# A change to a kernel

A Trainium2 kernel in raw Bass. Each change is traced through the code before it is run; then its result is given, and at the end why.

## The inputs

From the reference program:

~~~python
kernel_name = 'mk_decoder_preln_d1_seqx_r4_104d21'
~~~

The reference program's inputs, by name, type and shape:

~~~text
x: float32 [8, 512, 256]
ctx_1024: float32 [8, 512, 256]
mask_BxSxS2_ik1: int32 [8, 512, 512]
L0_attn_ln_g: float32 [256]
L0_attn_ln_b: float32 [256]
L0_attn_w_qkvb: float32 [256, 1024]
L0_attn_b_qkvb: float32 [1024]
L0_attn_w_out: float32 [256, 256]
L0_attn_b_out: float32 [256]
L0_xattn_gamma: float32 [256]
L0_xattn_beta: float32 [256]
L0_ffn_ln_g: float32 [256]
L0_ffn_ln_b: float32 [256]
L0_ffn_w1: float32 [1024, 256]
L0_ffn_w2: float32 [256, 1024]
~~~

## The kernel

This version passes the check below. Parts that the changes do not touch are left out, as marked.

~~~python
import math
from contextlib import ExitStack
import numpy as np
import concourse.bass as bass
from concourse import mybir
F32 = mybir.dt.float32
BF16 = mybir.dt.bfloat16
I32 = mybir.dt.int32
ALU = mybir.AluOpType
ACT = mybir.ActivationFunctionType
AX = mybir.AxisListType
P = 128
B, S, D = 8, 512, 256
NH, HD = 16, 16
NW = S // P
NT = B * NW
DC = D // P
FF = 1024
FC = FF // P
CT = 16
NCK = S // CT
CW = NH * CT
CONSTS = 16
SEED = float(0x5F3759DF)
# ... lines 25 to 27 left out
NORM_EPS = 1e-6
NEG = -9000000000000000.0
ROUND = 12582912.0
# ... lines 31 to 44 left out
ORDER = [(0, 0), (0, 1), (0, 2), (1, 0), (1, 1), (1, 2), (0, 3), (1, 3)] + [(b, w) for b in range(2, B) for w in range(NW)]
# ... lines 46 to 76 left out
class Chain:
    def __init__(self, engine, sem):
        self.engine, self.sem, self.k = engine, sem, 0
    def issue(self, instruction):
        self.k += 1
        instruction.then_inc(self.sem, 1)
        return self.k
    def need(self, place):
        self.engine.wait_ge(self.sem, place)
    def __call__(self, instruction):
        self.need(self.issue(instruction))
    def restart(self):
        self.engine.sem_clear(self.sem)
        self.k = 0
def decoder(nc, x, ctx, mask, ln_g, ln_b, w_qkvb, b_qkvb, w_out, b_out, x_gamma, x_beta,
# ... lines 92 to 95 left out
    def everywhere(v):
        return v.rearrange("(a n) -> a n", a=1).broadcast_to([P, v.shape[0]])
    with ExitStack() as stack:
        def sb(name, shape, dt=F32):
            return stack.enter_context(nc.sbuf_tensor(name, shape, dt))
        def sem(name):
            return stack.enter_context(nc.semaphore(name))
        xs = sb("xs", [P, NT, D])
        ident = sb("ident", [P, P])
        ident_b = sb("ident_b", [P, P], BF16)
        ones = sb("ones", [P, P])
        stats = sb("stats", [P, NT, 6])
        mean = sb("mean", [P, NT])
        factors = sb("factors", [P, 2, NT])
        rstd, scale1 = factors[:, 0, :], factors[:, 1, :]
        shift1 = sb("shift1", [P, NT])
        tmp = [sb(f"tmp{k}", [P, NT]) for k in range(4)]
        scrap = [sb(f"scrap{k}", [P, D], BF16)[:, :] for k in range(2)]
# ... lines 114 to 120 stand in the diff
        gam = sb("gam", [P, 2])
        wabs = sb("wabs", [P, 8])
        wsum = sb("wsum", [P, 2])
        rgam = sb("rgam", [P, 2])
        columns = sb("columns", [P, 6 * DC])
        lng_s, lnb_s, bcol = columns[:, 0:DC], columns[:, DC:2 * DC], columns[:, 2 * DC:6 * DC]
        floors = sb("floors", [P, 2, 2])
        xn = [sb(f"xn{k}", [P, D]) for k in range(2)]
        nT = [sb(f"nT{k}", [P, DC, P]) for k in range(2)]
        parity = sb("parity", [P, 2])
        nparity = sb("nparity", [P, 2])
        ARENA = NT * FF
        arena = sb("arena", [P, ARENA])
        at = [0]
        def take(n):
            at[0] += n
            assert at[0] <= ARENA
            return arena[:, at[0] - n:at[0]]
        y = arena[:, ARENA - NT * D:ARENA].rearrange("p (n d) -> p n d", n=NT)
        xc = y
        ctx_s = [take(NW * D).rearrange("p (k n) -> p k n", k=NW) for _ in range(2)]
        mask_s = [take(NW * S).bitcast(I32).rearrange("p (w n) -> p w n", w=NW) for _ in range(2)]
# ... lines 143 to 145 left out
        cbuf = take(NH * 48)
        sq = take(CW)
        betas_at = at[0]
        beta = [take(CW) for _ in range(4)]
        attn = [take(NH * P) for _ in range(2)]
        PR = take(1920)
        third = at[0]
        G1, G2, G3, G4 = take(1024), take(512), take(512), take(128)
        prod = take(1024)
        red = take(128)
        assert at[0] - third >= NW * (D + S)
        sexp_flat, kexp_flat, wq_flat = take(NH * P), take(NH // 2 * P), take(DC * 4 * D)
        sexp = sexp_flat.rearrange("p (h n) -> p h n", h=NH)
        kexp = kexp_flat.rearrange("p (b n) -> p b n", b=NH // 2)
        wq_s = wq_flat.rearrange("p (c n) -> p c n", c=DC)
# ... lines 161 to 166 stand in the diff
            mask_s.append(arena[:, m0:m0 + NW * S].bitcast(I32).rearrange("p (w n) -> p w n", w=NW))
        ctxT = [wq_flat[:, k * DC * S:(k + 1) * DC * S].rearrange("p (c n) -> p c n", c=DC) for k in range(2)]
        vector_rows = PR[0:6 * DC, 0:P]
# ... lines 170 to 174 left out
        xg_s, xb_s, fg_s, fb_s = (sexp_flat[:, k * D:(k + 1) * D] for k in range(4))
        at[0] = 0
        gT = take(NT * FF)
        g = gT.rearrange("p (n f) -> p n f", n=NT)
        WORK = 7900
        work = sb("work", [P, WORK])
# ... lines 181 to 187 left out
        wo_s = take_work(DC * D).rearrange("p (c n) -> p c n", c=DC)
# ... lines 189 to 191 left out
        ust = take_work(2 * D).rearrange("p (e n) -> p e n", e=2)
        oT = take_work(CW)
        upd = take_work(CW)
        rn_wide = take_work(CW)
        nrm = [take_work(NH) for _ in range(3)]
# ... lines 197 to 251 left out
        ps = [stack.enter_context(nc.psum_tensor(f"ps{k}", [P, 512], F32)) for k in range(4)]
# ... lines 253 to 256 left out
        psO = [psX[:, 0:D], psY[:, 0:D]]
        tok_ps = [ps[3], psX, psY]
        psS, psR = ps[3], [psX, psY]
        (consts, dve, pool_own, tern_ready, tern_T, tern_out, abs_ready, abs_sum,
         stat_ready, biases_ready, factors_ready, rounded, bounded, x_sums) = [sem(n) for n in (
             "consts dve pool_own tern_ready tern_T tern_out abs_ready abs_sum "
             "stat_ready biases_ready factors_ready rounded bounded x_sums").split()]
        w_in, vec_in, vec_T, vec_ready, wo_in, wraw_in, const_in = (
            sem(n) for n in "w_in vec_in vec_T vec_ready wo_in wraw_in const_in".split())
        x_in = [sem(f"x_in{k}") for k in range(len(X_GROUPS))]
        xs_in = [sem(f"xs_in{k}") for k in range(4)]
        (u_done, ut_ready, pre1, pre2, prod1, prod2, sexp_dve, kt_ready, rn_ready, k_ready, c_ready, x_done) = [
            sem(n) for n in ("u_done ut_ready pre1 pre2 prod1 prod2 sexp_dve kt_ready rn_ready k_ready c_ready "
                             "x_done").split()]
        (sexp_act, upd_out, ust_ready, kexp_ready, att_out, kraw_ready, oT_ready, dq_ready, beta_ready, nT_ready, qe_ready,
         xn_ready, xr_ready) = [sem(n) for n in (
             "sexp_act upd_out ust_ready kexp_ready att_out kraw_ready oT_ready dq_ready beta_ready nT_ready qe_ready "
             "xn_ready xr_ready").split()]
        (s_mm, uT_mm, g1_mm, g2_mm, ret_mm, rn_T, att_mm, k_mm, q_mm, beta_mm, n_mm, o_mm, w_mm, xn_T) = [
            sem(n) for n in ("s_mm uT_mm g1_mm g2_mm ret_mm rn_T att_mm k_mm q_mm beta_mm n_mm o_mm w_mm "
                             "xn_T").split()]
        att_masked, xb_ready, seeded, half_masked, pool_chain = (sem(n) for n in "att_masked xb_ready seeded half_masked pool_chain".split())
        ctx_in = [sem(f"ctx_in{k}") for k in range(4)]
        (ctx_T, ctxT_ready, q_ready, q_T, qT_ready, logit_mm, logit_ready, prob_ready,
         prob_T, probT_ready, pv_ready, y_ready) = [sem(n) for n in (
             "ctx_T ctxT_ready q_ready q_T qT_ready logit_mm logit_ready prob_ready "
             "prob_T probT_ready pv_ready y_ready").split()]
        (hq_ready, hq_T, hqT_ready, up_mm, act_own, gabs,
         gr_ready, gc_ready, ga_ready, gd_ready, down_mm, out_ready, stored) = [sem(n) for n in (
# ... lines 286 to 291 stand in the diff
         h_ready, h_last, habs_ready, cand_taken) = [sem(n) for n in (
             "means_known squares_known q_known yn_known hn_known hn_ready xbeta_ready y_scaled x2_ready h_scaled "
             "h_ready h_last habs_ready cand_taken").split()]
        found = sem("found")
        part = [sem(f"part{k}") for k in range(2)]
        whole = [sem(f"whole{k}") for k in range(2)]
        slow_part = [sem(f"slow_part{k}") for k in range(2)]
        slow_whole = [sem(f"slow_whole{k}") for k in range(2)]
        slow_own = [sem(f"slow_own{k}") for k in range(2)]
        scale_ready = [sem(f"scale_ready{k}") for k in range(2)]
        C = 2
        block = stack.enter_context(nc.Block())
        def query_bank(n):
            return psG[:, 0:D]
        def logit_bank(n):
            return (ps[1][:, :], psG[:, 512:1024], ps[0][:, :])[n % 3]
        def prob_bank(n):
            return 3 - n % 2
        def context_bank(b, c):
            return ((ps[3][:, :], psG[:, 512:1024]), (ps[2][:, :], psX[:, :]))[b][c]
        piece_bank = psG[:, D:2 * D]
        def flat(ap):
            return ap.rearrange("p a n -> p (a n)")
        def turned_norms_bank(m):
            return psS if m < 2 else ps[1]
        def wraw_piece(p):
            return flat(wraw[p // 4])[:, p % 4 * 512:p % 4 * 512 + 512]
        def load_x(engine, k, b):
            first, last = X_GROUPS[k]
            rows = x[b:b + 1, first * CT:last * CT, :].rearrange("a (n t) d -> t (a n) d", t=CT)
            engine.dma_start(xc[b * CT:(b + 1) * CT, first:last, :], rows).then_inc(x_in[k], 16)
        @block.sync
        def _(sp):
# ... lines 325 to 340 left out
            for j in range(NCK):
# ... lines 342 to 346 left out
                if j == NCK - 2:
                    sp.wait_ge(ret_mm, NCK)
                    for t, vec in ((xg_s, x_gamma), (xb_s, x_beta), (fg_s, f_g), (fb_s, f_b)):
                        sp.dma_start(t[:, :], everywhere(vec)).then_inc(const_in, 16)
                if j == NCK - 1:
                    sp.wait_ge(u_done, NCK)
                    context(2)
                sp.wait_ge(x_done, j + 1)
                for b in range(B):
                    sp.dma_start(xs[c * CT:(c + 1) * CT, w * B + b, :], xc[b * CT:(b + 1) * CT, j, :]).then_inc(xs_in[w], 16)
            sp.wait_ge(o_mm, NCK)
# ... lines 358 to 368 left out
        def _(pool):
            G = nc.gpsimd
            G.memset(ident[:, :], 0.0).then_inc(pool_own, 1)
            G.memset(block16[:, :], -1.0).then_inc(pool_own, 1)
            G.memset(ones[:, :], 1.0).then_inc(consts, 1)
            pool.wait_ge(pool_own, 2)
            blocks = block16[:, :].rearrange("p (h i) -> p h i", h=NH // DC)
            G.affine_select(out=blocks, in_=blocks, compare_op=ALU.is_ge, fill=0.0, base=0,
                            pattern=[[-HD, NH // DC], [0, HD]], channel_multiplier=1).then_inc(pool_own, 1)
            pool.wait_ge(pool_own, 3)
            G.affine_select(out=blocks, in_=blocks, compare_op=ALU.is_ge, fill=0.0, base=HD - 1,
                            pattern=[[HD, NH // DC], [0, HD]], channel_multiplier=-1).then_inc(consts, 1)
            G.affine_select(out=ident[:, :], in_=ident[:, :], compare_op=ALU.not_equal, fill=1.0,
                            base=0, pattern=[[-1, P]], channel_multiplier=1).then_inc(consts, 1)
            pool.wait_ge(consts, 3)
            G.tensor_copy(ident_b[:, :], ident[:, :]).then_inc(consts, 1)
            G.memset(cbuf, 0.0).then_inc(consts, 1)
            for k in range(5):
                G.memset(padded[:, 2 * k, :], 0.0).then_inc(consts, 1)
            G.memset(kexp.rearrange("p b n -> p (b n)"), 0.0).then_inc(consts, 1)
            G.memset(sexp.rearrange("p h n -> p (h n)"), 0.0).then_inc(consts, 1)
            G.memset(ust.rearrange("p e n -> p (e n)"), 0.0).then_inc(consts, 1)
            G.memset(G3, 0.0).then_inc(consts, 1)
            pool.wait_ge(consts, 14)
            g3 = G3.rearrange("p (q t s) -> p q t s", t=2, s=4)
            for t in range(2):
                G.memset(g3[:, :, t, 2 + t], 1.0).then_inc(consts, 1)
            def mask_attention(j):
                pool.wait_ge(att_out, 4 * (j + 1))
                keys = attn[j % 2].rearrange("p (h t) -> p h t", h=NH)
                G.affine_select(out=keys, in_=keys, compare_op=ALU.is_ge, fill=0.0, base=0,
                                pattern=[[0, NH], [1, P]], channel_multiplier=-1).then_inc(half_masked, 1)
                pool.wait_ge(half_masked, j + 1)
                pairs = attn[j % 2].rearrange("p (h b t) -> p h b t", h=NH, t=CT)
                G.affine_select(out=pairs, in_=pairs, compare_op=ALU.is_ge, fill=0.0, base=0,
                                pattern=[[0, NH], [-CT, B], [0, CT]], channel_multiplier=1).then_inc(att_masked, 1)
# ... lines 405 to 420 stand in the diff
                G.tensor_scalar(t, t, ROUND + 1.0, ROUND - 1.0, ALU.min, ALU.max).then_inc(bounded, 1)
            def row_norms(w):
# ... lines 423 to 429 stand in the diff
                key_norms(m)
            pool.wait_ge(wo_in, 32)
            for j in range(NCK):
                pool.wait_ge(u_done, j + 1)
# ... lines 434 to 439 stand in the diff
                    row_norms(ROW_NORMS_AT[j])
# ... lines 441 to 446 stand in the diff
                pool.wait_ge(q_ready, n + 1)
                G.tensor_tensor(xs[:, i, :], xs[:, i, :], xb_s, ALU.add).then_inc(xbeta_ready, 1)
            def attended_added(n):
# ... lines 450 to 453 left out
                G.tensor_tensor(y[:, i, :], y[:, i, :], xg_s, ALU.mult).then_inc(y_scaled, 1)
                pool.wait_ge(y_scaled, n + 1)
                G.tensor_tensor(xs[:, i, :], xs[:, i, :], y[:, i, :], ALU.add).then_inc(x2_ready, 1)
            def hidden_scaled(n):
# ... lines 458 to 460 left out
                G.tensor_tensor(t, t, fg_s, ALU.mult).then_inc(h_scaled, 1)
                pool.wait_ge(h_scaled, n + 1)
                G.tensor_tensor(t, t, fb_s, ALU.add).then_inc(h_ready, 1)
            pool.wait_ge(const_in, 64)
            def roots(first, end, root, gain, floor, shift, ready):
                own(G.tensor_scalar(root[:, first:end], s2[:, first:end], gain, floor, ALU.mult, ALU.add))
                own(G.tensor_tensor(root[:, first:end], root[:, first:end], half[:, 0:end - first], ALU.pow))
                own(G.tensor_scalar(s1[:, first:end], s1[:, first:end], -1.0, None, ALU.mult))
                G.tensor_tensor(shift[:, first:end], s1[:, first:end], root[:, first:end], ALU.mult).then_inc(ready, 1)
            def last_roots():
                pool.wait_ge(last_moments, 1)
                roots(3 * B, NT, qr, 1.0, LN_EPS, qs, last_known)
# ... lines 473 to 493 left out
            def quantised(i):
                t = absb[i % 2][:, :]
                pool.wait_ge(hq_ready, i - 1)
                G.tensor_scalar(t, flat(y[:, 4 * i:4 * i + 4, :]), sq_s[:, 0:1], 127.0, ALU.mult, ALU.min).then_inc(hs_ready, 1)
                pool.wait_ge(hs_ready, i - 1)
                G.tensor_scalar(t, t, -128.0, ROUND, ALU.max, ALU.add).then_inc(hr_ready, 1)
# ... lines 500 to 503 left out
        def _(act):
            A = nc.scalar
            def state(j):
                act.wait_ge(s_mm, j)
                for r in range(2, 4):
                    rows = slice(32 * r, 32 * r + 32)
                    for e in range(2):
                        cols = slice(32 * r + HD * e, 32 * r + HD * e + HD)
                        last = A.activation(sexp[rows, :, cols],
                                            psS[rows, :].rearrange("p (h n) -> p h n", n=32)[:, :, HD * e:HD * e + HD],
                                            ACT.Copy, scale=nparity[rows, e:e + 1])
                last.then_inc(sexp_act, 1)
            def updates_out(j):
                act.wait_ge(u_done, j + 1)
                act.wait_ge(uT_mm, j)
                A.activation(upd.rearrange("p (h t) -> p h t", t=CT),
                             cbuf.rearrange("p (h s) -> p h s", s=48)[:, :, 0:CT], ACT.Copy).then_inc(upd_out, 1)
            def updates_turned(j):
                act.wait_ge(uT_mm, j + 1)
                act.wait_ge(o_mm, j)
                for e in range(2):
                    last = A.activation(ust[:, e, :].rearrange("p (h e d) -> p e h d", e=2, d=HD)[:, e],
                                        ps[0][:, 0:D].rearrange("p (h e d) -> p e h d", e=2, d=HD)[:, e], ACT.Copy)
                last.then_inc(ust_ready, 1)
            def keys_spread(j):
                act.wait_ge(kt_ready, j + 1)
                act.wait_ge(s_mm, j)
                for r in range(4):
                    rows = slice(32 * r, 32 * r + 32)
                    last = A.activation(kexp[rows, :, 32 * r:32 * r + 32],
                                        kt[rows, :].rearrange("p (b n) -> p b n", n=32), ACT.Copy)
                last.then_inc(kexp_ready, 1)
            def attention_out(j, r):
# ... lines 537 to 539 left out
                A.activation(attn[j % 2][:, r * 512:(r + 1) * 512], ps[(2, 0)[r % 2]][:, :], ACT.Copy).then_inc(att_out, 1)
            def keys(m):
                act.wait_ge(k_mm, m + 1)
                act.wait_ge(n_mm, m)
                for f in range(DC):
                    A.activation(kq[m % 4][:, f * P:(f + 1) * P], ps[1][:, f * P:(f + 1) * P], ACT.Identity,
                                 bias=bcol[:, DC + f:DC + f + 1])
# ... lines 547 to 552 stand in the diff
                A.activation(oT.rearrange("p (h t) -> p h t", t=CT),
                             psR[j % 2][:, :].rearrange("p (h k t) -> p h k t", k=2, t=CT)[:, :, 1], ACT.Copy, scale=-1.0).then_inc(oT_ready, 1)
            def queries(m):
                act.wait_ge(q_mm, m + 1)
                for f in range(DC):
                    last = A.activation(kq[m % 4][:, CW + f * P:CW + (f + 1) * P], ps[2][:, f * P:(f + 1) * P], ACT.Identity,
                                        bias=bcol[:, f:f + 1])
                last.then_inc(dq_ready, 1)
            def betas(m):
                act.wait_ge(beta_mm, m + 1)
                for f in range(DC):
                    last = A.activation(beta[m % 4][:, f * P:(f + 1) * P], ps[0][:, f * P:(f + 1) * P], ACT.Sigmoid,
                                        bias=bcol[:, 3 * DC + f:3 * DC + f + 1])
                last.then_inc(beta_ready, 1)
            def scaled_by_feature(m):
                act.wait_ge(xn_T, m + 1)
                for c in range(DC):
                    last = A.activation(nT[m % 4][:, c, :], ps[0][:, c * P:(c + 1) * P], ACT.Identity,
                                        bias=lnb_s[:, c:c + 1], scale=lng_s[:, c:c + 1])
                last.then_inc(nT_ready, 1)
            def queries_by_parity(j):
                act.wait_ge(att_mm, 4 * j)
                act.wait_ge(dq_ready, j + 1)
                for e in range(2):
                    last = A.activation(qe[:, :, e, :], kq[j % 4][:, CW:2 * CW].rearrange("p (f t) -> p f t", f=DC),
                                        ACT.Copy, scale=nparity[:, e:e + 1])
                last.then_inc(qe_ready, 1)
            def normed_x(i):
# ... lines 581 to 583 left out
                A.activation(xn[i % 2][:, :], xc[:, i, :], ACT.Identity,
                             bias=mean[:, i:i + 1], scale=scale1[:, i:i + 1]).then_inc(xn_ready, 1)
            def residual(j):
                act.wait_ge(xn_ready, j + 1)
                A.activation(xc[:, j, :], xc[:, j, :], ACT.Identity,
                             bias=shift1[:, j:j + 1], scale=rstd[:, j:j + 1]).then_inc(xr_ready, 1)
# ... lines 590 to 631 left out
            def weights_turned(q):
                act.wait_ge(tern_T, q + 1)
                if q < 2:
                    A.activation(w1t[:, q, :], ps[q][:, :].bitcast(BF16), ACT.Copy).then_inc(tern_out, 1)
                else:
                    A.activation(flat(w2t[:, 4 * (q - 2):4 * (q - 2) + 4, :]), psT[q - 2].bitcast(BF16), ACT.Copy).then_inc(tern_out, 1)
            def row_sums(i):
# ... lines 639 to 642 left out
                A.activation(scrap[i % 2], xs[:, i, :], ACT.Copy, accum_out=s1[:, i:i + 1]).then_inc(act_own, 1)
            def row_means(w):
                act.wait_ge(act_own, (w + 1) * B)
                A.activation(qs[:, w * B:(w + 1) * B], s1[:, w * B:(w + 1) * B], ACT.Copy, scale=-1.0 / D).then_inc(means_known, 1)
# ... lines 647 to 674 left out
            def context_whole(b, c):
                act.wait_ge(ctx_T, DC * b + c + 1)
                A.activation(ctxT[b][:, c, :], context_bank(b, c), ACT.Copy).then_inc(ctxT_ready, 1)
            def context_piece(b, p):
# ... lines 679 to 681 left out
                A.activation(ctxT[b % 2][:, p // 2, p % 2 * D:p % 2 * D + D], piece_bank, ACT.Copy).then_inc(ctxT_ready, 1)
            def query(n):
# ... lines 684 to 691 left out
                A.activation(xn[n % 2][:, :], xs[:, i, :], ACT.Identity, bias=qs[:, i:i + 1],
                             scale=qr[:, i:i + 1]).then_inc(q_ready, 1)
            def query_turned(n):
# ... lines 695 to 697 left out
                A.activation(flat(nT[n % 2][:, :, :]), query_bank(n), ACT.Copy, scale=-1.0 / math.sqrt(D)).then_inc(qT_ready, 1)
# ... lines 699 to 704 left out
            def probabilities_turned(n):
# ... lines 706 to 708 left out
                A.activation(probT[n % 2], ps[prob_bank(n)][:, :], ACT.Copy).then_inc(probT_ready, 1)
            def attended_normed(n):
# ... lines 711 to 713 left out
                A.activation(y[:, i, :], y[:, i, :], ACT.Identity, bias=shift1[:, n:n + 1],
                             scale=rstd[:, n:n + 1]).then_inc(yn_ready, 1)
            def hidden_normed(n):
# ... lines 717 to 719 left out
                A.activation(y[:, i, :], xs[:, i, :], ACT.Identity, bias=shift1[:, n:n + 1],
                             scale=scale1[:, n:n + 1]).then_inc(hn_ready, 1)
# ... lines 722 to 730 left out
            def exists(i):
                return 0 <= i < NCK
# ... lines 733 to 743 left out
            for m in range(3):
                queries(m)
                betas(m)
# ... lines 747 to 754 stand in the diff
            act.wait_ge(biases_ready, 1)
            act.wait_ge(consts, CONSTS)
            for j in range(NCK + 1):
                m = j + 3
                if j >= 1 and exists(j):
                    state(j)
                if exists(j - 1):
                    updates_out(j - 1)
                if exists(j):
                    queries_by_parity(j)
                    if j < NCK - 1:
                        keys_spread(j)
                if exists(j - 1):
                    updates_turned(j - 1)
                if j == NCK:
# ... lines 770 to 773 left out
                if exists(j):
                    attention_out(j, 0)
                    attention_out(j, 1)
                if exists(m + 2):
                    normed_x(m + 2)
                if exists(j):
# ... lines 780 to 782 left out
                if exists(j):
                    early_work(j)
                    early_stats(j)
                if exists(j - 1):
                    outputs_turned(j - 1)
                if exists(m):
# ... lines 789 to 794 stand in the diff
                    query(0)
                    query(1)
                    context_whole(0, 0)
# ... lines 798 to 825 left out
            def quantised(i):
# ... lines 827 to 829 left out
                A.activation(hq[i % 2][:, :], absb[i % 2][:, :], ACT.Copy, bias=-ROUND).then_inc(hq_ready, 1)
            def turned(i):
# ... lines 832 to 834 left out
                A.activation(hqT[i % 2][:, :], psT[i % 2].bitcast(BF16), ACT.Copy).then_inc(hqT_ready, 1)
            def gelu(i, f):
                n = i * FC + f
                act.wait_ge(up_mm, n + 1)
                A.activation(gT[:, n * 512:(n + 1) * 512], ps[n % 3][:, :], ACT.Gelu, scale=deq[:, 0:1]).then_inc(gabs, 1)
# ... lines 840 to 854 left out
            A.activation(two_g, two, ACT.Gelu, scale=deq[:, 0:1]).then_inc(cand_ready, 1)
            def scaled(u):
                A.activation(gT[:, u * FF:(u + 1) * FF], gT[:, u * FF:(u + 1) * FF], ACT.Copy,
                             scale=sq_s[:, 1:2], bias=ROUND).then_inc(gr_ready, 1)
# ... lines 859 to 871 left out
        def _(v):
            V = nc.vector
            own = Chain(v, dve)
            v.sem_inc(out_ready, C)
            T = [t[:, 0:NT] for t in tmp]
# ... lines 877 to 898 left out
            def input_sums(k):
                n0, n1 = X_GROUPS[k]
                a, b, c, e = (stats[:, n0:n1, i] for i in (1, 4, 2, 5))
                total, apart, squares = columns_of(k, *T[0:3])
# ... lines 903 to 913 left out
            def input_seed(k, squares):
                t, f = root_of(k), columns_of(k, factors)[0]
                for e, (by, floor) in enumerate(((1.0, LN_EPS), (1.0 + LN_EPS, LN_EPS * LN_EPS))):
                    if k == 0:
                        own.issue(V.scalar_tensor_tensor(t[:, e, :], squares, by / D, floors[:, e, :], ALU.mult, ALU.add))
                    else:
                        own.issue(V.tensor_scalar(t[:, e, :], squares, by / D, floor, ALU.mult, ALU.add))
# ... lines 921 to 939 left out
            def late_inputs(k, slots):
                v.wait_ge(x_sums, 7 * slots)
                total, squares = columns_of(k, mean, rstd)
                input_seed(k, squares)
                input_cubic(k)
                input_newton(k)
# ... lines 946 to 951 stand in the diff
            C16 = cbuf.rearrange("p (h s) -> p h s", s=48)[:, :, 0:CT]
            g1 = G1.rearrange("p (h t s) -> p h t s", t=8, s=8)
            g2 = G2.rearrange("p (q t s) -> p q t s", t=4, s=4)
            g3 = G3.rearrange("p (q t s) -> p q t s", t=2, s=4)
            def solve(j, between):
                g2h = G2.rearrange("p (h a n) -> p h a n", a=2, n=16)
                g3h = G3.rearrange("p (h a n) -> p h a n", a=4, n=8)
                g4h = G4.rearrange("p (h a) -> p h a", a=8)
                for t in range(1, CT):
                    if t % 4 == 3:
                        continue
                    if t % 2:
                        own(V.tensor_tensor(red[:, 0:NH], g4h[:, :, t // 2], C16[:, :, t - 1], ALU.mult))
                        own(V.tensor_tensor(C16[:, :, t], C16[:, :, t], red[:, 0:NH], ALU.add))
                    elif t % 4 == 2:
                        a = t // 4
                        part = prod[:, 0:NH * 8].rearrange("p (h t s) -> p h t s", t=2, s=4)
                        own(V.tensor_tensor(part, g3h[:, :, a].rearrange("p h (t s) -> p h t s", s=4),
                                            C16[:, :, 4 * a:4 * a + 4].rearrange("p h (a s) -> p h a s", a=1).broadcast_to([P, NH, 2, 4]),
                                            ALU.mult))
                        last = V.tensor_reduce(C16[:, :, t:t + 2], part, AX.X, ALU.add)
                        if t == CT - 2:
                            last.then_inc(u_done, 1)
                            v.wait_ge(u_done, j + 1)
                        else:
                            own(last)
                    else:
                        n, a = (8, 0) if t == 8 else (4, t // 8)
                        src = g1 if n == 8 else g2h[:, :, a].rearrange("p h (t s) -> p h t s", s=4)
                        part = prod[:, 0:NH * n * n].rearrange("p (h t s) -> p h t s", t=n, s=n)
                        sums = red[:, 0:NH * n].rearrange("p (h t) -> p h t", t=n)
                        own(V.tensor_tensor(part, src,
                                            C16[:, :, t - n:t].rearrange("p h (a s) -> p h a s", a=1).broadcast_to([P, NH, n, n]),
                                            ALU.mult))
                        own(V.tensor_reduce(sums, part, AX.X, ALU.add))
                        own(V.tensor_tensor(C16[:, :, t:t + n], C16[:, :, t:t + n], sums, ALU.add))
                    for work_on, m in between.get(t, ()):
                        work_on(m)
            def keys_normed(m):
# ... lines 991 to 1006 left out
            def scale_near(m):
# ... lines 1008 to 1019 left out
                folded = red[:, 0:2 * NH * 4].rearrange("p (q s) -> p q s", s=2)
                own(V.tensor_tensor(folded, g3[:, :, 0, 0:2],
                                    G4.rearrange("p (q a b) -> p q a b", a=2, b=1)[:, :, 1].broadcast_to([P, NH * 4, 2]), ALU.mult))
                own.issue(V.tensor_tensor(g3[:, :, 1, 0:2], g3[:, :, 1, 0:2], folded, ALU.add))
            def far_products(m):
# ... lines 1025 to 1029 left out
            def near_products(m):
# ... lines 1031 to 1037 left out
            def state(j):
                v.wait_ge(s_mm, j)
                v.wait_ge(ret_mm, j)
                for r in range(2):
                    rows = slice(32 * r, 32 * r + 32)
                    last = V.tensor_tensor(sexp[rows, :, 32 * r:32 * r + 32], psS[rows, :].rearrange("p (h n) -> p h n", n=32),
# ... lines 1044 to 1059 stand in the diff
            def start_chunk(m):
                v.wait_ge(ret_mm, m + 1)
                v.wait_ge(upd_out, m)
                for f in range(DC):
                    heads = slice(f * B, (f + 1) * B)
                    last = V.scalar_tensor_tensor(C16[:, heads],
                                                  psR[m % 2][:, :].rearrange("p (h k t) -> p h k t", k=2, t=CT)[:, heads, 0],
                                                  bcol[:, 2 * DC + f:2 * DC + f + 1],
# ... lines 1068 to 1077 stand in the diff
                last.then_inc(known, 1)
            def last_stats():
                v.wait_ge(xs_in[3], 16 * B * 8)
# ... lines 1081 to 1125 left out
            def exists(i):
                return 0 <= i < NCK
# ... lines 1128 to 1137 left out
            V.tensor_copy(columns[:, :], ps[2][:, 0:6 * DC]).then_inc(vec_ready, 1)
            v.wait_ge(vec_ready, 1)
            v.wait_ge(consts, CONSTS)
            heads_of = ident[:, :].rearrange("p (h e d) -> p e h d", e=2, d=HD)
            for e in range(2):
                own(V.tensor_reduce(parity[:, e:e + 1], heads_of[:, e], AX.XY, ALU.add))
# ... lines 1144 to 1156 stand in the diff
            scale_far(0)
            keys_turned(0)
            scale_near(0)
# ... lines 1160 to 1166 stand in the diff
                if exists(j) and j < NCK - 1:
                    updates_turned(j)
                if exists(j + 1):
                    scale_far(j + 1)
                if j == NCK:
                    masked(0)
                    masked(1)
# ... lines 1174 to 1187 stand in the diff
                    scale_near(j + 1)
                if exists(j + 2):
                    far_products(j + 2)
                if exists(j + 2):
                    near_products(j + 2)
                if exists(j + 1):
# ... lines 1194 to 1457 left out
        def _(pe):
            M = nc.tensor
            def ternary_sums():
                pe.wait_ge(abs_ready, 8)
                pe.wait_ge(kraw_ready, 15)
                M.matmul(ps[1][:, 32:40], ones[:, :], wabs[:, :], start=True, stop=True).then_inc(abs_sum, 1)
# ... lines 1464 to 1480 left out
            def updates_turned(j):
                pe.wait_ge(upd_out, j + 1)
                pe.wait_ge(att_out, 4 * (j + 1))
                pe.wait_ge(beta_ready, min(j + 4, NCK))
                pe.wait_ge(nT_ready, min(j + 5, NCK))
# ... lines 1486 to 1493 left out
            def far_gram(m, f):
                pe.wait_ge(prod1, m + 1)
                pe.wait_ge(pre2, m)
                M.matmul(psG[:, f * 512:(f + 1) * 512], block16[:, :], PR[:, f * 512:(f + 1) * 512],
                         start=True, stop=True).then_inc(g1_mm, 1)
            def retrieval(m):
# ... lines 1500 to 1506 left out
                for h in range(NH):
                    a, b = 1 if h == 0 else 0, 2 if h == NH - 1 else 3
# ... lines 1509 to 1511 left out
            def norms_turned(m):
                pe.wait_ge(rn_ready, m + 1)
                pe.wait_ge(k_ready, m)
                if m == 14:
                    pe.wait_ge(factors_ready, 1)
                for f in range(DC):
                    last = M.transpose(turned_norms_bank(m)[:, f * P:(f + 1) * P], rn_wide[:, f * P:(f + 1) * P], ident[:, :])
                last.then_inc(rn_T, 1)
            def attention(j, r):
# ... lines 1521 to 1527 stand in the diff
                    pe.wait_ge(att_out, 4 * j + r - 1)
                rows = slice(32 * r, 32 * r + 32)
                for f in range(DC):
                    last = M.matmul(ps[(2, 0)[r % 2]][:, f * 2 * P:(f + 1) * 2 * P], kq[j % 4][rows, f * P:(f + 1) * P],
                                    qe[rows, f].rearrange("p e t -> p (e t)"), start=True, stop=True)
                last.then_inc(att_mm, 1)
            def project(out, m, s, sem):
                for f in range(DC):
                    first = s * D + f * P
# ... lines 1537 to 1539 left out
                last.then_inc(sem, 1)
            def queries(m):
                pe.wait_ge(dq_ready, m)
                pe.wait_ge(nT_ready, m + 1)
                project(ps[2], m, 0, q_mm)
            def betas(m):
                project(ps[0], m, 3, beta_mm)
            def keys(m):
                pe.wait_ge(seeded, m)
                if m >= 3:
                    pe.wait_ge(k_ready, m)
                project(ps[1], m, 1, k_mm)
            def values(m):
                into = psR[m % 2][:, :].rearrange("p (f b k t) -> p f k b t", f=DC, k=2, t=CT)
                for f in range(DC):
                    first = 2 * D + f * P
# ... lines 1556 to 1560 left out
            def key_sums(m):
                pe.wait_ge(kraw_ready, m + 1)
                pick = block16[:, :].rearrange("p (h d) -> p h d", d=HD)[:, :, 0]
                for f in range(DC):
                    last = M.matmul(ps[1][:, f * B:(f + 1) * B], sq[:, f * P:(f + 1) * P], pick, start=True, stop=True)
                last.then_inc(n_mm, 1)
            def outputs(j):
# ... lines 1568 to 1576 stand in the diff
                                            attn[j % 2][:, at_:at_ + P].rearrange("p (b t) -> p b t", t=CT),
                                            start=False, stop=True, skip_group_check=True)
                last.then_inc(o_mm, 1)
            def mixed(j, m):
                if m < NCK:
                    pe.wait_ge(dq_ready, m + 1)
# ... lines 1583 to 1589 stand in the diff
            def turn(m):
                pe.wait_ge(xn_ready, m + 1)
                pe.wait_ge(beta_ready, m)
                for c in range(DC):
                    last = M.transpose(ps[0][:, c * P:(c + 1) * P], xn[m % 2][:, c * P:(c + 1) * P], ident[:, :])
                last.then_inc(xn_T, 1)
            def context_whole(b, c):
                pe.wait_ge(ctx_in[b], 32)
# ... lines 1598 to 1604 stand in the diff
            def context_piece(b, p):
                pe.wait_ge(ctx_in[b % 4], 32 * (b // 4 + 1))
                pe.wait_ge(ctxT_ready, PIECES[b] + p)
# ... lines 1608 to 1619 left out
            def logits(n):
                b, _ = ORDER[n]
                pe.wait_ge(ctxT_ready, PIECES[b + 1])
                pe.wait_ge(qT_ready, n + 1)
                if n == 0:
                    pe.wait_ge(k_ready, NCK)
                elif n == 2:
                    pe.wait_ge(ust_ready, NCK)
                elif n >= 3:
                    pe.wait_ge(logit_ready, n - 2)
                for c in range(DC):
                    last = M.matmul(logit_bank(n), nT[n % 2][:, c, :], ctxT[b % 2][:, c, :], start=c == 0, stop=c == DC - 1)
                last.then_inc(logit_mm, 1)
# ... lines 1633 to 1639 stand in the diff
                    last = M.transpose(ps[prob_bank(n)][:, u * P:(u + 1) * P], prob[n % 2][:, u * P:(u + 1) * P], ident[:, :])
                last.then_inc(prob_T, 1)
            def attend(n):
                b, _ = ORDER[n]
# ... lines 1644 to 1650 left out
            def exists(i):
                return 0 <= i < NCK
            pe.wait_ge(consts, 1)
            for _ in range(30):
# ... lines 1655 to 1657 left out
            M.transpose(ps[2][:, 0:6 * DC], vector_rows, ident[0:6 * DC, 0:6 * DC]).then_inc(vec_T, 1)
# ... lines 1659 to 1669 left out
            norms_turned(0)
            turn(2)
            values(0)
            far_gram(0, 0)
            far_gram(0, 1)
# ... lines 1675 to 1677 left out
            norms_turned(1)
# ... lines 1679 to 1683 left out
            for j in range(NCK + 1):
                m = j + 3
                if exists(j - 1):
                    if j - 1 < NCK - 1:
                        state(j - 1)
                if j >= 1 and exists(j):
                    near_gram(j)
                    retrieval(j)
                if exists(j - 1):
                    updates_turned(j - 1)
                if j == NCK:
                    logits(1)
                    query(2)
# ... lines 1697 to 1715 stand in the diff
                    if j == 0:
                        norms_turned(2)
                    pe.wait_ge(att_out, 4 * j + 4)
# ... lines 1719 to 1722 left out
                if exists(j - 1):
                    mixed(j - 1, m)
                if exists(j + 1) and j >= 1:
# ... lines 1726 to 1730 left out
                if exists(m):
                    key_sums(m)
                if exists(m + 1):
                    turn(m + 1)
                if j == NCK - 1:
# ... lines 1736 to 1806 left out
            def up_by_token(i, f):
                n, r, half = i * FC + f, f // 2, f % 2
# ... lines 1809 to 1854 left out
~~~

## The check

Each version is built for the chip and then run in the instruction-level simulator with its race detector on. The run must end, and the outputs must be finite and agree with the reference within bounds. A version can fail by a data race, a semaphore race, a deadlock, NaN or inf, wrong values, a read of memory that it has not written, or a refusal by the build. The simulator fills memory that was never written with NaN and refuses most reads of bytes that still belong to an earlier tile. The race detector takes semaphore waits and drains, with what follows from them, as order. Queue order serves between TensorE's matmuls and transposes, except in the row-tile case below; on another engine it does not order a compute instruction's write after an earlier compute instruction's read, whatever the distance. It also counts as data races, when nothing orders them, two engines on one PSUM bank and 32-partition quadrant, reads included; two matmuls from different row tiles of one tiling mode into one bank and quadrant; and two Pool instructions in which different Q7 cores both read or both write the same 16 partitions, the cores being counted from each operand's start partition. A wait on an engine's compute instruction covers its earlier compute instructions. Most reads of SBUF or PSUM bytes last written under another tensor's name are refused, padding included.

## Change 1, to the kernel above

~~~diff
--- before.py
+++ after.py
@@ -114,7 +114,7 @@
         sums_of = sb("sums_of", [P, 4, NT])
         qr, qs, s1, s2 = (sums_of[:, k, :] for k in range(4))
         variances, newton = sums_of[:, 0:2, :], sums_of[:, 2:4, :]
-        half = sb("half", [P, B])[:, :]
+        half = sb("half", [P, NH])[:, :]
         w1q = sb("w1q", [P, FC, D], BF16)
         w2q = sb("w2q", [P, DC, FF], BF16)
         w2t = w1q
@@ -161,6 +161,7 @@
         bb_s = take(D)
         block16 = take(P)
         nT += [take(D).rearrange("p (c t) -> p c t", c=DC) for _ in range(2)]
+        mixed_s = take(D)
         assert at[0] <= ARENA - NT * D, at[0]
         for c0, m0 in ((third, third + NW * D), (betas_at, betas_at + 4 * CW + NH * P)):
             ctx_s.append(arena[:, c0:c0 + NW * D].rearrange("p (k n) -> p k n", k=NW))
@@ -286,6 +287,7 @@
              "hq_ready hq_T hqT_ready up_mm act_own gabs "
              "gr_ready gc_ready ga_ready gd_ready down_mm out_ready stored").split()]
         yn_ready, hr_ready, hs_ready, tok_mm, picked, cand_ready = [sem(n) for n in "yn_ready hr_ready hs_ready tok_mm picked cand_ready".split()]
+        mixed_out = sem("mixed_out")
         last_known, att_moments, hid_moments, last_moments = [
             sem(n) for n in "last_known att_moments hid_moments last_moments".split()]
         (means_known, squares_known, q_known, yn_known, hn_known, hn_ready, xbeta_ready, y_scaled, x2_ready, h_scaled,
@@ -405,16 +407,16 @@
             own = Chain(pool, pool_chain)
             def key_norms(m):
                 pool.wait_ge(seeded, m + 1)
-                ss, root, sqr = nrm
-                for n in range(3):
-                    own(G.tensor_tensor(sqr, root, root, ALU.mult))
-                    own(G.tensor_tensor(sqr, sqr, ss, ALU.mult))
-                    own(G.tensor_scalar(sqr, sqr, -0.5, 1.5, ALU.mult, ALU.add))
-                    if n < 2:
-                        own(G.tensor_tensor(root, root, sqr, ALU.mult))
+                ss, root, length = nrm
+                own(G.tensor_scalar(length, ss, NORM_EPS * NORM_EPS, None, ALU.max))
+                own(G.tensor_tensor(root, length, half, ALU.pow))
                 pool.wait_ge(rn_T, m)
-                wide = [t.rearrange("p (h a) -> p h a", a=1).broadcast_to([P, NH, HD]) for t in (sqr, root)]
-                G.tensor_tensor(rn_wide.rearrange("p (h d) -> p h d", d=HD), wide[0], wide[1], ALU.mult).then_inc(rn_ready, 1)
+                G.tensor_copy(rn_wide.rearrange("p (h d) -> p h d", d=HD),
+                              root.rearrange("p (h a) -> p h a", a=1).broadcast_to([P, NH, HD])).then_inc(rn_ready, 1)
+            def x_added(j):
+                pool.wait_ge(mixed_out, j + 1)
+                pool.wait_ge(xb_ready, j + 1)
+                G.tensor_tensor(xc[:, j, :], xc[:, j, :], mixed_s, ALU.add).then_inc(x_done, 1)
             def bounded_weights(p):
                 pool.wait_ge(rounded, p + 1)
                 t = wraw_piece(p)
@@ -423,7 +425,7 @@
                 cols = slice(w * B, (w + 1) * B)
                 pool.wait_ge(squares_known, (w + 1) * B)
                 own(G.tensor_scalar(qr[:, cols], s2[:, cols], 1.0 / D, LN_EPS, ALU.mult, ALU.add))
-                own(G.tensor_tensor(qr[:, cols], qr[:, cols], half, ALU.pow))
+                own(G.tensor_tensor(qr[:, cols], qr[:, cols], half[:, 0:B], ALU.pow))
                 G.tensor_tensor(qs[:, cols], qs[:, cols], qr[:, cols], ALU.mult).then_inc(q_known, 1)
             own(G.memset(half, -0.5))
             for m in range(3):
@@ -434,6 +436,8 @@
                 pool.wait_ge(xr_ready, j + 1)
                 G.tensor_tensor(xc[:, j, :], xc[:, j, :], bb_s, ALU.add).then_inc(xb_ready, 1)
                 mask_attention(j)
+                if j >= 1:
+                    x_added(j - 1)
                 if j + 3 < NCK:
                     key_norms(j + 3)
                 if j in ROW_NORMS_AT:
@@ -441,6 +445,7 @@
                 if 12 <= j < 16:
                     for p in range(2 * (j - 12), 2 * (j - 12) + 2):
                         bounded_weights(p)
+            x_added(NCK - 1)
             def beta_added(n):
                 b, w = ORDER[n]
                 i = w * B + b
@@ -547,6 +552,14 @@
                     last = A.activation(sq[:, f * P:(f + 1) * P], ps[1][:, f * P:(f + 1) * P], ACT.Square,
                                         bias=bcol[:, DC + f:DC + f + 1])
                 last.then_inc(kraw_ready, 1)
+            def key_sums_out(m):
+                act.wait_ge(n_mm, m + 1)
+                act.wait_ge(rn_ready, m)
+                A.activation(nrm[0], ps[1][:, 0:NH], ACT.Copy, scale=-1.0).then_inc(seeded, 1)
+            def mixed_copied(j):
+                act.wait_ge(w_mm, j + 1)
+                act.wait_ge(x_done, j)
+                A.activation(mixed_s, ps[2][:, 0:D], ACT.Copy).then_inc(mixed_out, 1)
             def outputs_turned(j):
                 act.wait_ge(o_mm, j + 1)
                 act.wait_ge(w_mm, j)
@@ -747,8 +760,10 @@
                 keys(m)
                 if m == 0:
                     scaled_by_feature(1)
+                    key_sums_out(0)
                 else:
                     normed_x(2 * m)
+                    key_sums_out(m)
                     scaled_by_feature(m + 1)
                     if m == 1:
                         normed_x(3)
@@ -789,6 +804,10 @@
                     queries(m)
                     betas(m)
                     keys(m)
+                if exists(j - 1):
+                    mixed_copied(j - 1)
+                if exists(m):
+                    key_sums_out(m)
                 if exists(m + 1):
                     scaled_by_feature(m + 1)
                 if j == NCK - 1:
@@ -946,6 +965,7 @@
                 input_factors(k, total, 1.0)
             def ternary_factors():
                 v.wait_ge(abs_sum, 1)
+                v.wait_ge(seeded, 15)
                 own(V.tensor_reduce(wsum[:, :], ps[1][:, 32:40].rearrange("p (k n) -> p k n", k=2), AX.X, ALU.add))
                 own(V.tensor_scalar(gam[:, :], wsum[:, :], 1.0 / (FF * D), 1e-5, ALU.mult, ALU.add))
                 V.reciprocal(rgam[:, :], gam[:, :]).then_inc(factors_ready, 1)
@@ -1044,16 +1064,6 @@
                                            block16[rows, 32 * r:32 * r + 32].rearrange("p (a n) -> p a n", a=1).broadcast_to([32, NH, 32]),
                                            ALU.mult)
                 last.then_inc(sexp_dve, 1)
-            def key_norms(m):
-                v.wait_ge(n_mm, m + 1)
-                v.wait_ge(rn_ready, m)
-                ss, root, _ = nrm
-                squares, half = ps[1][:, 0:NH], ps[1][:, NH:2 * NH]
-                own(V.tensor_scalar(squares, squares, -1.0, NORM_EPS * NORM_EPS, ALU.mult, ALU.max))
-                own.issue(V.tensor_copy(ss, squares))
-                own(V.tensor_scalar(half.bitcast(I32), squares.bitcast(I32), 1, None, ALU.logical_shift_right))
-                own(V.tensor_scalar(root.bitcast(I32), half.bitcast(I32), -1.0, SEED, ALU.mult, ALU.add))
-                v.sem_inc(seeded, 1)
             def keys_turned(m):
                 v.wait_ge(kexp_ready, m)
                 V.transpose(kt, kq[m % 4][:, 0:CW]).then_inc(kt_ready, 1)
@@ -1068,10 +1078,6 @@
                                                   beta[m % 4].rearrange("p (h t) -> p h t", t=CT)[:, heads], ALU.add, ALU.mult)
                 last.then_inc(c_ready, 1)
                 v.wait_ge(c_ready, m + 1)
-            def x_added(j):
-                v.wait_ge(w_mm, j + 1)
-                v.wait_ge(xb_ready, j + 1)
-                V.tensor_tensor(xc[:, j, :], xc[:, j, :], ps[2][:, 0:D], ALU.add).then_inc(x_done, 1)
             def aggregated(first, end, known):
                 for n in range(first, end):
                     last = V.bn_aggr(sums_of[:, 2:4, n], stats[:, n, :])
@@ -1144,13 +1150,11 @@
             own(V.tensor_scalar(nparity[:, :], parity[:, :], -1.0, None, ALU.mult))
             v.sem_inc(biases_ready, 1)
             input_stats(1)
-            key_norms(0)
             input_sums(1)
             input_seed(1, columns_of(1, T[2])[0])
             input_cubic(1)
             input_newton(1)
             input_factors(1, input_total(1), -0.5)
-            key_norms(1)
             keys_normed(0)
             far_products(0)
             near_products(0)
@@ -1160,7 +1164,7 @@
             start_chunk(0)
             for j in range(NCK + 1):
                 if j == 0:
-                    solve(0, {2: ((key_norms, 2),), 4: ((keys_normed, 1), (far_products, 1)), 8: ((near_products, 1),),
+                    solve(0, {4: ((keys_normed, 1), (far_products, 1)), 8: ((near_products, 1),),
                               12: ((keys_normed, 2),)})
                 elif exists(j):
                     solve(j, {4: ((keys_normed, j + 2),)} if exists(j + 2) else {})
@@ -1174,14 +1178,10 @@
                     least(0)
                     masked(2)
                     least(1)
-                if exists(j - 1):
-                    x_added(j - 1)
                 if exists(j + 1) and j + 1 < NCK - 1:
                     keys_turned(j + 1)
                 if exists(j + 1):
                     state(j + 1)
-                if exists(j + 3):
-                    key_norms(j + 3)
                 if j == 11:
                     ternary_factors()
                 if exists(j + 1):
@@ -1521,7 +1521,7 @@
                 if r == 0:
                     pe.wait_ge(qe_ready, j + 1)
                     if j >= 1:
-                        pe.wait_ge(x_done, j - 1)
+                        pe.wait_ge(mixed_out, j - 1)
                 elif r == 1:
                     pe.wait_ge(ust_ready, j)
                 else:
@@ -1568,9 +1568,9 @@
                 pe.wait_ge(ust_ready, j + 1)
                 pe.wait_ge(att_masked, j + 1)
                 into = psR[j % 2][:, :].rearrange("p (f b k t) -> p f k b t", f=DC, k=2, t=CT)
-                for r in range(4):
-                    for f in range(DC):
-                        for e in range(2):
+                for f in range(DC):
+                    for e in range(2):
+                        for r in range(4):
                             at_ = r * 512 + (2 * f + e) * P
                             cols = slice(f * P + 32 * r, f * P + 32 * r + 32)
                             last = M.matmul(into[32 * r:32 * r + 32, f, 1], ust[:, e, cols],
@@ -1583,7 +1583,7 @@
                 else:
                     pe.wait_ge(att_out, min(4 * (j + 2), 4 * NCK))
                 pe.wait_ge(oT_ready, j + 1)
-                pe.wait_ge(x_done, j)
+                pe.wait_ge(mixed_out, j)
                 for c in range(DC):
                     last = M.matmul(ps[2][:, 0:D], oT[:, c * P:(c + 1) * P], wo_s[:, c, :], start=c == 0, stop=c == DC - 1)
                 last.then_inc(w_mm, 1)
@@ -1598,7 +1598,7 @@
                 if b == 0:
                     pe.wait_ge(pre2, NCK)
                 else:
-                    pe.wait_ge(x_done, NCK - 1)
+                    pe.wait_ge(mixed_out, NCK - 1)
                 for u in range(NW):
                     last = M.transpose(context_bank(b, c)[:, u * P:(u + 1) * P], ctx_s[b][:, u, c * P:(c + 1) * P], ident[:, :])
                 last.then_inc(ctx_T, 1)
@@ -1633,7 +1633,7 @@
             def probabilities(n):
                 pe.wait_ge(prob_ready, n + 1)
                 if n == 1:
-                    pe.wait_ge(x_done, NCK)
+                    pe.wait_ge(mixed_out, NCK)
                 elif n >= 2:
                     pe.wait_ge(probT_ready, n - 1)
                 for u in range(NW):
@@ -1697,19 +1697,23 @@
                     context_whole(1, 0)
                     context_whole(1, 1)
                     pe.wait_ge(ctxT_ready, 4)
-                for f in range(2):
-                    if exists(j):
-                        attention(j, 2 * f)
-                        attention(j, 2 * f + 1)
-                    if exists(j + 1) and j >= 1:
-                        far_gram(j + 1, f)
-                    if f == 0 and exists(j + 2) and j >= 1:
-                        norms_turned(j + 2)
+                if exists(j + 1) and j >= 1:
+                    far_gram(j + 1, 0)
+                if exists(j):
+                    attention(j, 0)
+                    attention(j, 1)
+                if exists(j - 1):
+                    outputs(j - 1)
+                if exists(j):
+                    attention(j, 2)
+                    attention(j, 3)
+                if exists(j + 1) and j >= 1:
+                    far_gram(j + 1, 1)
+                if exists(j + 2) and j >= 1:
+                    norms_turned(j + 2)
                 if j == 0:
                     far_gram(1, 0)
                     far_gram(1, 1)
-                if exists(j - 1):
-                    outputs(j - 1)
                 if exists(m):
                     pe.wait_ge(att_out, 4 * j + 3)
                     queries(m)
~~~

### Trace

1. The hunks in order.
- `half` grows from [P, 8] to [P, 16].
- `mixed_s = take(D)`, a new arena slice; new semaphore `mixed_out`.
- Pool `key_norms`: Newton steps replaced by `max` and `pow` on `nrm`; `rn_wide` by copy. New Pool `x_added` reads `mixed_s`, increments `x_done`.
- `row_norms` uses `half[:, 0:B]`.
- Pool loop calls `x_added(j - 1)` after `mask_attention(j)`, and `x_added(31)` after the loop.
- ScalarE: `key_sums_out` (`ps[1][:, 0:16]` to `nrm[0]`, `seeded`), `mixed_copied` (`ps[2]` to `mixed_s`, `mixed_out`), and their calls.
- `ternary_factors` waits `seeded >= 15`.
- VectorE `key_norms`, `x_added` and their calls removed.
- TensorE waits on `x_done` become `mixed_out` in `attention`, `mixed`, `context_whole`, `probabilities`.
- `outputs` loop order; main TensorE loop order of `far_gram`, `attention`, `outputs`, `norms_turned`.

2. Space and operands. `mixed_s` is 256 more elements under the name `arena`, guarded by `assert at[0] <= ARENA - NT * D` (24576). The slices reused for the third and fourth contexts start at `third` and `betas_at`, below `mixed_s`. Pool reads only SBUF now; the PSUM reads are on ScalarE, which may read PSUM. Pool `pow` with `half` as second input keeps the form of `row_norms`, all operands starting at partition 0; `half` is set whole by `own(G.memset(half, -0.5))`.

3. Values. `block16` holds -1, so `key_sums` gives the negated sums; `scale=-1.0` restores them, `max(ss, 1e-12)` then `pow(-0.5)` is the inverse root that Newton approximated. The values agree.

4. `nrm[0]`: ScalarE writes after `rn_ready >= m`, which Pool raises after its chained read of `ss` for m-1. Pool reads after `seeded >= m + 1`. `root` for m+1 is rewritten after the `rn_ready` copy of m reads it; Pool first waits `seeded >= m + 2`, which follows ScalarE's wait `rn_ready >= m + 1`. Closed through that chain.

5. `mixed_s` and `ps[2]`: the copy waits `w_mm >= j + 1` and `x_done >= j`, the Pool read waits `mixed_out >= j + 1`. `mixed(j)` waits `mixed_out >= j`. `attention(j, 0)` writes `ps[2]` waiting only `mixed_out >= j - 1`, while `mixed_copied(j-2)` is increment j-1 and `mixed(j-2)` is the last mix issued before it. This matches. `xc[:, j]` is ordered by `xb_ready`. Counts reach 32 on both semaphores.

6. Deadlock? Iteration j of Pool: `x_added(j-1)` needs `mixed_copied(j-1)` in ScalarE iteration j, which needs `mixed(j-1)` in TensorE iteration j; that needs `att_masked >= j`, raised in Pool iteration j-1. `key_norms(j+3)` needs `key_sums_out(j+3)`, which needs `rn_ready >= j+3` from Pool iteration j-1. TensorE now runs `outputs(j-1)` after `attention(j, 1)`; both need `ust_ready >= j`, which ScalarE raises before `attention_out(j, 0)`. `mixed_copied(j-1)` follows `keys(m)` on ScalarE, needing `k_mm >= m + 1`; the TensorE `keys(m)` call is in left-out lines 1719 to 1722, and `attention(j,0)` needs only the previous iteration's copy. `far_gram(j+1, 0)` moved first: it needs `prod1 >= j + 2` and `pre2 >= j + 1`, from VectorE iteration j-1. No cycle appears in the printed lines.

7. `outputs` order. All matmuls have `start=False`, stationary operand `ust[:, e, cols]` from partition 0 with 128 rows, so one row tile; outputs differ by quadrant. For each (r, f), e=0 still precedes e=1. Queue order serves. Moved earlier, it writes `psR[(j-1) % 2]` after `retrieval(j)` wrote `psR[j % 2]`. VectorE's read of that bank, `start_chunk(j-1)`, precedes `u_done`, then `upd_out`, `uT_mm`, `ust_ready >= j`. Closed.

8. Bank `ps[1]`, ScalarE against TensorE. The Trainium skill, "PSUM — Partial Sum Buffer", states that two engines on one bank and quadrant collide even at disjoint columns. `key_sums_out(m)` reads after `n_mm >= m + 1`; `keys(m+1)` waits `seeded >= m + 1`. `norms_turned(m')` writes `ps[1]` for m' >= 2. In TensorE iteration j it is `norms_turned(j+2)`, waiting `rn_ready >= j + 3`, which follows `seeded >= j + 3`, that is `key_sums_out(j+2)`, the last read so far. For j=0, `norms_turned(2)` likewise waits `rn_ready >= 3`. Closed.

9. Bank `ps[1]`, ScalarE against VectorE. `keys_normed(m')` (body left out) presumably reads the turned norms; `keys(m)` waits `k_ready >= m` before writing, so `key_sums_out(m)` follows `keys_normed(m-1)`. `keys_normed(m)` follows `rn_T`, after `seeded >= m + 1`. For m=2, `k_ready` is not waited, but `keys_normed(0)` and `(1)` use `psS`.

10. `ternary_sums`: which count matters? It waits `abs_ready >= 8` and `kraw_ready >= 15`, then writes `ps[1][:, 32:40]`. `kraw_ready = 15` is ScalarE `keys(14)`, iteration j=11. The call site is left out. It must follow `keys(14)` on TensorE, which waited `seeded >= 14`, so `key_sums_out(13)` is done. If it precedes `key_sums(14)`, then `key_sums_out(14)` follows through `n_mm >= 15`, a wait covering earlier TensorE instructions. If it followed `key_sums(14)`, the old VectorE `key_norms(14)` would have raced it too, with only `n_mm >= 15` as a wait; the explicit `kraw_ready >= 15` wait, redundant after `key_sums(14)`, places it before. VectorE's read in `ternary_factors` now waits `seeded >= 15`, after `key_sums_out(14)`. Later writers: `norms_turned(14)` waits `factors_ready`; `keys(15)` at j=12 follows `norms_turned(14)` in the same iteration. `key_sums_out(15)` follows that. The new wait closes the pair.

11. Waits lost with `x_done`. `probabilities(1)` writes `ps[2]`, whose last reader is `mixed_copied(31)`: `mixed_out >= 32`. `context_whole(1, 0)` writes `ps[2]` at j=32 after `mixed_out >= 31`; `mixed(31)` then waits `mixed_out >= 31`, with `ctxT_ready >= 4` between. `y` aliases `xc`; later writes of `y` were ordered through `x_done` waits on SyncE and `xs_in`, in lines partly left out. VectorE lost its waits on `w_mm` and `xb_ready`: `start_chunk(j+1)` reads `psR[(j+1) % 2]`, which ScalarE `outputs_turned(j-1)` also reads. Previously `x_added(j-1)` waited `w_mm >= j`, implying `oT_ready >= j`. Now the order is `ret_mm >= j + 2`; `retrieval(j+1)` follows `mixed(j-1)`, which waited `oT_ready >= j`. Closed. `state(j+1)` waits its own `s_mm` and `ret_mm`.

12. `norms_turned(j+2)` moved later: `keys_normed(j+2)` inside `solve(j)` waits for it, and it follows `attention(j, 3)`, `outputs(j-1)` and `far_gram(j+1, 1)`; none need `u_done >= j + 1`. `outputs(j-1)` needs Pool iteration j-1 up to its mask, needing `u_done >= j`. It needs `rn_ready >= j + 3`, Pool iteration j-1 after `x_added(j-2)`, from ScalarE iteration j-1. Available.

13. Weighing. No printed line shows a race or cycle. The riskiest access is the VectorE read of `ps[1][:, 32:40]` beside ScalarE's new read of that bank, closed by `v.wait_ge(seeded, 15)`. Residual risk lies in left-out prologue and tail lines. The forecast is a pass.

Verdict before the run: it passes the check (chance of passing: 66 in 100).

### Result

The version passed the check. It also gave the right result on a Trainium2 chip.

## Why change 1 passed

A near version failed with a data race:

~~~text
PsumBankConflict: PSUM bank conflict (core 0): DVE READ(ps1) and the earlier Activation READ(ps1) both use PSUM bank 1, partitions 0-31, and nothing orders them: the earlier instruction is Activation instruction #489 and engine DVE is only synchronized with Activation instructions through #487.
Prior Instruction I-2465 : ACT Activation wait:S[rn_ready]>=14 out=[dt.float32@work_set+7680:[[7900, 128], [1, 16]]] in=[dt.float32@ps1_set:[[512, 128], [1, 16]], 0, -1, 0] func=ActivationFunctionType.Copy  update:S[seeded]++1
[cut]
~~~

From that version to this one:

~~~diff
--- before.py
+++ after.py
@@ -966,4 +966,5 @@
             def ternary_factors():
                 v.wait_ge(abs_sum, 1)
+                v.wait_ge(seeded, 15)
                 own(V.tensor_reduce(wsum[:, :], ps[1][:, 32:40].rearrange("p (k n) -> p k n", k=2), AX.X, ALU.add))
                 own(V.tensor_scalar(gam[:, :], wsum[:, :], 1.0 / (FF * D), 1e-5, ALU.mult, ALU.add))
~~~

The weakest place is bank `ps[1]`. The change moves the key-sum read from VectorE to ScalarE (`key_sums_out`, columns `0:NH`), while VectorE's `ternary_factors` still reads `ps[1][:, 32:40]`. The rule comes from the Trainium skill, "PSUM — Partial Sum Buffer": two engines on one bank and quadrant collide, reads against reads and disjoint columns included. The message applies the same rule.

Before the change both reads were on VectorE, `key_norms(14)` ahead of `ternary_factors()` at `j == 11`, so no second engine was involved.

The message's earlier instruction waits `rn_ready>=14`, copies 16 columns with scale -1 and increments `seeded`: that is `key_sums_out(14)`. The VectorE instruction is cut; it is likely the `tensor_reduce` of `ternary_factors`. In the near version its own wait was `abs_sum`, which reaches ScalarE through `kraw_ready >= 15`, the last instruction of `keys(14)`. ScalarE then issues `mixed_copied(10)` and `key_sums_out(14)`, which fits the gap from #487 to #489.

`v.wait_ge(seeded, 15)` waits for the fifteenth increment (m = 0 to 14), which is `key_sums_out(14)`. The next ScalarE use of the bank, `keys(15)`, comes behind `k_ready >= 15` and `norms_turned(14)`, which waits `factors_ready`. The near version on a chip: not run.

The trace in hindsight. Step 10 decided it: "VectorE's read in `ternary_factors` now waits `seeded >= 15`, after `key_sums_out(14)`", which matches the ScalarE read that the message names.

Several steps rested on left-out lines. Step 10 inferred that `ternary_sums` precedes `key_sums(14)` and where `keys(15)` is called. Step 9 guessed the body of `keys_normed`. Step 6 relied on the unprinted `keys(m)` call and on the sources of `prod1` and `pre2`. Step 11 relied on the tail writes of `y`. Step 2 did not total the arena. The pass settles the arena assert, the deadlock doubt and these orderings as the race detector counts them, and the chip run gave the right result.

To carry over. When a PSUM read moves from one engine to another, list every remaining access to that bank and quadrant by the old engine, reads at other columns included. Check that semaphore waits (with counts that cover the earlier access) or drains, with what follows from them, order each of them against the moved read.
